# Vision transformer tower with per-token head attention and expert-choice MoE layer

A Trainium2 kernel in raw Bass, and a series of changes to it. Each change is traced through the code, then its result is given.

The kernel embeds 1184 tokens as ten tiles of 128, then runs every tile through normalisation, attention among the 16 heads of each token, an MLP and a final normalisation. Each engine executes its own program in an `nc.Block()`. The tensor, scalar, vector and GPSIMD queues each work through turns that mix steps of tiles from s-2 to s+2, partly in `Fori` loops. After the tiles, the kernel runs a shared expert, a 30-round threshold search that picks tokens for each of 16 experts, and the experts themselves, whose rows are gathered and scattered by indirect DMA. Only counting semaphores order the engines, with `Step.times` turning a tile number into the count to wait for.

## The inputs

The reference program's inputs, by name, type and shape:

~~~text
x: float32 [32, 3, 96, 96]
L0_tok_W: float32 [256, 768]
L0_tok_b: float32 [256]
L0_tok_class_token: float32 [1, 1, 256]
L0_tok_pos_embedding: float32 [1, 37, 256]
L0_attn_ln1_w: float32 [256]
L0_attn_ln1_b: float32 [256]
L0_attn_q_w: float32 [256, 256]
L0_attn_q_b: float32 [256]
L0_attn_k_w: float32 [256, 256]
L0_attn_k_b: float32 [256]
L0_attn_v_w: float32 [256, 256]
L0_attn_v_b: float32 [256]
L0_attn_o_w: float32 [256, 256]
L0_attn_o_b: float32 [256]
L0_attn_ln2_w: float32 [256]
L0_attn_ln2_b: float32 [256]
L0_attn_fc_w: float32 [1024, 256]
L0_attn_fc_b: float32 [1024]
L0_attn_proj_w: float32 [256, 1024]
L0_attn_proj_b: float32 [256]
L0_ffn_gate_w: float32 [16, 256]
L0_ffn_Wg: float32 [16, 1024, 256]
L0_ffn_Wu: float32 [16, 1024, 256]
L0_ffn_Wd: float32 [16, 256, 1024]
L0_ffn_Sg: float32 [512, 256]
L0_ffn_Su: float32 [512, 256]
L0_ffn_Sd: float32 [256, 512]
~~~

## The kernel

This version passes the check below. Parts that the changes do not touch are left out, as marked.

~~~python
from contextlib import ExitStack
import numpy as np
import concourse.bass as bass
from concourse import mybir
P = 128
IMAGES, GRID, PATCH_K = 32, 36, 768
SEQ = GRID + 1
T = IMAGES * SEQ
TILES = -(-T // P)
TP = TILES * P
D = 256
KC = D // P
TKC = PATCH_K // P
H, HD = 16, 16
HH = H // 2
MLP = 1024
MC = MLP // P
E = 16
C = int(T * 2.0 / E)
HC = C // 2
SH = 512
SC = SH // P
ROW = D + E
BASE = SEQ + 2
BITS = 30
NOWHERE = 4096.0
PAIRS = MC // 2
WGU = 2 * KC * MLP
WEX = WGU + MC * D
EPS = 1e-5
COL_LN1W, COL_LN1B, COL_LN2W, COL_LN2B, COL_FCB = 0, 2, 4, 6, 8
COLS = 16
B_QKV, B_O, B_PROJ, BIASES = 0, 3 * D, 4 * D, 5 * D
PARTS = (0, 32, 64)
BP = PARTS[-1] + 1
K_ID, K_TRI = 0, P
K_CHUNK = 2 * P
K_PART = K_CHUNK + TILES * E
K_LIM = K_PART + TILES * E
K_IOTA = K_LIM + TILES * E
KCOLS = K_IOTA + HC
# ... lines 42 to 45 left out
ALU = mybir.AluOpType
ACT = mybir.ActivationFunctionType
AX = mybir.AxisListType.X
class Step:
    def __init__(self, i, c):
        self.i, self.c, self.par = i, c, c % 2
    @property
    def n(self):
        return self.i * 2 + self.c
    @property
    def half(self):
        return self.i + self.c // 2
    def off(self, k):
        return Step(self.i, self.c + k)
    def times(self, per, plus):
        return self.i * (2 * per) + (self.c * per + plus)
def vit_tower(nc, patches, sel, wtok, base, wqkv, bias, wo, wfc, wproj, cols, gate,
              wsh, wsd, wex, consts, out):
    with ExitStack() as ctx:
        def sb(name, shape, dt=F32):
            return ctx.enter_context(nc.sbuf_tensor(name, shape, dt))
        def sem(name):
            return ctx.enter_context(nc.semaphore(name))
        bank = [ctx.enter_context(nc.psum_tensor(f"bank{n}", [P, 512], F32)) for n in range(8)]
        ps_tok, ps_tr, ps_qk, ps_v, ps_o = bank[0], bank[1], bank[2], bank[3], bank[4]
        ps_fc, ps_proj = (bank[5], bank[6]), bank[7]
        ps_num = bank[0][:, D:D + HH * HD]
        ps_xn, ps_y = bank[3][:, D:2 * D], bank[7][:, D:2 * D]
        ps_logit, ps_count, ps_prefix, ps_slot = bank[0], bank[1], bank[0], bank[1][:, E:5 * E]
        ps_shared = (bank[2], bank[3], bank[5], bank[6])
        ps_sd = [bank[b][:, h * D:(h + 1) * D] for b in (4, 7, 5, 6) for h in range(2)]
        ps_gate, ps_up, ps_down = (bank[2], bank[5]), (bank[3], bank[6]), (bank[4], bank[7])
        ps_xt, ps_ot = bank[0], bank[1]
        rows = nc.dram_tensor("token_rows", (TP, ROW), F32).ap()
        kst = sb("kst", [P, KCOLS])
        ident = kst[:, K_ID:K_ID + P]
        colc = sb("colc", [P, COLS])
        nhalf = sb("nhalf", [P, 1])
        tri_b = sb("tri_b", [P, P], BF16)
        ones_b = sb("ones_b", [P, P], BF16)
        wtok_s = sb("wtok_s", [P, TKC, D])
        base_s = sb("base_s", [BASE, D])
        wqkv_s = sb("wqkv_s", [P, KC, 3 * D])
        bias_s = sb("bias_s", [BP, BIASES], BF16)
        wo_s = sb("wo_s", [P, KC, D])
        wfc_s = sb("wfc_s", [P, KC, MLP])
        wproj_s = sb("wproj_s", [P, MC, D])
        gate_s = sb("gate_s", [P, KC, E])
        wsh_s = sb("wsh_s", [P, KC, 2 * SH])
        wsd_s = sb("wsd_s", [P, SC, D])
        wex_s = [sb(f"wex_s{b}", [P, WEX]) for b in range(2)]
        patch_s = [sb(f"patch_s{b}", [P, TKC, P]) for b in range(2)]
        sel_s = [sb(f"sel_s{b}", [BASE, P]) for b in range(2)]
        h_all = sb("h_all", [P, TILES, D])
        x_all = sb("x_all", [P, TILES, D])
        hx = sb("hx", [P, D])
        stats = sb("stats", [P, 3, 6])
        mv = sb("mv", [P, 3, 2])
        tmp = sb("tmp", [P, 6])
        rstd = sb("rstd", [P, 4])
        xh = [sb(f"xh{b}", [P, D]) for b in range(2)]
        x2 = [sb(f"x2{b}", [P, D]) for b in range(2)]
        y_s = [sb(f"y_s{b}", [P, D]) for b in range(2)]
        xnT = sb("xnT", [P, KC, P])
        x2T = sb("x2T", [P, KC, P])
        attnT = sb("attnT", [P, KC, P])
        hidT = sb("hidT", [P, MC, P])
        neg = sb("neg", [P, 2 * D])
        expo = sb("expo", [P, 2 * D])
        qk = [sb(f"qk{b}", [P, 2 * D]) for b in range(2)]
        vx = [sb(f"vx{b}", [P, HD, H]) for b in range(2)]
        scratch = sb("scratch", [P, SC * TP])
        prod = [scratch[:, g * HH * D:(g + 1) * HH * D] for g in range(2)]
        raw, rest = (scratch[0:BP, x * BIASES:(x + 1) * BIASES] for x in range(2))
        qkt = sb("qkt", [P, H, H])
        num = sb("num", [P, HH, HD])
        den = sb("den", [P, H])
        rden = sb("rden", [P, H])
        attn = sb("attn", [P, D])
        yT = sb("yT", [P, KC, TP])
        mx = sb("mx", [P, TILES])
        score = sb("score", [P, TILES, E])
        sums = sb("sums", [P, TILES])
        cand = sb("cand", [P, E], I32)
        flip = sb("flip", [P, E], I32)
        cmp = sb("cmp", [P, TILES, E], BF16)
        ge = sb("ge", [P, TILES, 2, E], BF16)
        gef = sb("gef", [P, 2, TILES, E])
        pos = sb("pos", [P, TILES, E])
        pos2 = sb("pos2", [P, TILES, E])
        cgt = sb("cgt", [P, E])
        onehot = [sb(f"onehot{b}", [P, TILES, 2, HC], BF16) for b in range(2)]
        digits = sb("digits", [P, TILES, E, 4], BF16)
        slotf = sb("slotf", [HC, E, 4])
        warm = sb("warm", [1, 2])
        slot = sb("slot", [HC, E, 2], U32)
        gel_sh = sb("gel_sh", [P, 512])
        hshT = scratch[:].rearrange("p (m t) -> p m t", m=SC)
        o_init = [sb(f"o_init{b}", [P, D]) for b in range(2)]
        slot_g = [sb(f"slot_g{b}_{k}", [HC, 1], U32) for b in range(2) for k in range(2)]
        slot_s = [sb(f"slot_s{b}_{k}", [HC, 1], U32) for b in range(2) for k in range(2)]
        weight = [sb(f"weight{b}_{k}", [HC, 1]) for b in range(2) for k in range(2)]
        xg = [sb(f"xg{b}_{k}", [HC, ROW]) for b in range(2) for k in range(2)]
        taken = 0
        def part(n):
            nonlocal taken
            taken += n
            assert taken <= SC * TP
            return scratch[:, taken - n:taken]
        xgT = [part(KC * C).rearrange("p (k c) -> p k c", k=KC) for _ in range(2)]
        gel = [part(2 * C) for _ in range(2)]
        hexT = part(MC * C).rearrange("p (m c) -> p m c", m=MC)
        eoT = part(KC * C).rearrange("p (k c) -> p k c", k=KC)
        eo = [part(D)[0:HC] for _ in range(4)]
        w_in = {n: sem(f"in_{n}") for n in ("bias", "consts", "tok", "qkv", "o", "fc", "proj", "moe")}
        patch_in = [sem(f"patch_in{b}") for b in range(2)]
        gu_in = [sem(f"gu_in{b}") for b in range(2)]
        dn_in = [sem(f"dn_in{b}") for b in range(2)]
        y_out = [sem(f"y_out{b}") for b in range(2)]
        score_out = sem("score_out")
        init_out = [sem(f"init_out{b}") for b in range(2)]
        ones_made, casts_made, bias_made = sem("ones_made"), sem("casts_made"), sem("bias_made")
        tok_done, h_copied = sem("tok_done"), sem("h_copied")
        a_stats, a_rstd, x0_made, xh_made = sem("a_stats"), sem("a_rstd"), sem("x0_made"), sem("xh_made")
        xh_turned, xnT_made = sem("xh_turned"), sem("xnT_made")
        qk_done, v_done, neg_made, exp_made, v_made = sem("qk_done"), sem("v_done"), sem("neg_made"), sem("exp_made"), sem("v_made")
        qk_made, attn_made = sem("qk_made"), sem("attn_made")
        prod_made, num_done = sem("prod_made"), sem("num_done")
        attn_turned, attnT_made, o_done = sem("attn_turned"), sem("attnT_made"), sem("o_done")
        x1_made, c_stats, c_rstd, x2_made = sem("x1_made"), sem("c_stats"), sem("c_rstd"), sem("x2_made")
        x2_turned, x2T_made = sem("x2_turned"), sem("x2T_made")
        fc_done, hid_made = sem("fc_done"), sem("hid_made")
        proj_done, hx_made, h2_made = sem("proj_done"), sem("hx_made"), sem("h2_made")
        f_stats, f_rstd, y_made = sem("f_stats"), sem("f_rstd"), sem("y_made")
        y_turned, yT_made = sem("y_turned"), sem("yT_made")
        v_passed, p_passed = sem("v_passed"), sem("p_passed")
        v_chain, p_chain = sem("v_chain"), sem("p_chain")
        logits_done, centred, exps_made, scores_made = sem("logits_done"), sem("centred"), sem("exps_made"), sem("scores_made")
        cmp_made, counted = sem("cmp_made"), sem("counted")
        split_made, prefixed = sem("split_made"), sem("prefixed")
        digits_made, hot_made, slots_done, slots_made = sem("digits_made"), sem("hot_made"), sem("slots_done"), sem("slots_made")
        sgu_done, sgel_made, shid_made = sem("sgu_done"), sem("sgel_made"), sem("shid_made")
        sd_done, init_made = sem("sd_done"), sem("init_made")
        slot_copied = sem("slot_copied")
        row_in = [sem(f"row_in{b}") for b in range(2)]
        x_turned, xgT_made = sem("x_turned"), sem("xgT_made")
        egu_done, egel_made, ehid_made = sem("egu_done"), sem("egel_made"), sem("ehid_made")
        down_done, eoT_made, e_turned, eo_made = sem("down_done"), sem("eoT_made"), sem("e_turned"), sem("eo_made")
        scattered, weight_made = sem("scattered"), sem("weight_made")
        block = ctx.enter_context(nc.Block())
        SPAN = 2 * P
        SHARED = [(lo, m) for lo in range(0, TP, SPAN) for m in range(SC)]
        EARLY = 3
        FILL = [4 * (len(SHARED) - EARLY) * r // BITS for r in range(BITS + 1)]
        HIDE = {r: [j for j in range(EARLY, len(SHARED))
                    if min(q for q in range(BITS) if FILL[q + 1] >= 4 * (j - EARLY + 1)) + 2 == r]
                for r in range(BITS + 2)}
        @block.sync
        def _(sp):
            def load_patch(s):
                sp.dma_start(patch_s[s.par][:], patches[s.n]).then_inc(patch_in[s.par], 16)
                sp.dma_start(sel_s[s.par][:], sel[s.n]).then_inc(patch_in[s.par], 16)
# ... lines 208 to 214 left out
            def load_gu(s, e):
                sp.dma_start(wex_s[s.par][:, 0:WGU], wex[e, :, 0:WGU]).then_inc(gu_in[s.par], 16)
            def load_dn(s, e):
                sp.dma_start(wex_s[s.par][:, WGU:WEX], wex[e, :, WGU:WEX]).then_inc(dn_in[s.par], 16)
            def store_y(s):
                sp.wait_ge(y_made, s.times(1, 1))
                sp.dma_start(rows[bass.ds(s.n * P, P), 0:D], y_s[s.par][:]).then_inc(y_out[s.par], 16)
            def next_patch(s):
                sp.wait_ge(tok_done, s.times(1, -1))
                load_patch(s)
# ... lines 225 to 253 left out
        def _(gp):
            gp.memset(bias_s[:], 0.0)
            gp.memset(nhalf[:], -0.5)
            gp.memset(ones_b[:], 1.0)
            gp.memset(warm[:], 0.0).then_inc(ones_made, 1)
            gp.wait_ge(ones_made, 1)
            def inverse_root(k, var, base_count):
                gp.sem_inc(p_passed, 1)
                gp.tensor_scalar(tmp[:, k:k + 1], var, EPS, None, ALU.add).then_inc(p_chain, 1)
                gp.wait_ge(p_chain, base_count(1))
                return gp.tensor_tensor(rstd[:, k:k + 1], tmp[:, k:k + 1], nhalf[:], ALU.pow)
            def norm_c(s, at):
                gp.wait_ge(c_stats, s.times(1, 1))
                inverse_root(1, mv[:, 1, 1:2], at).then_inc(c_rstd, 1)
            def norm_a(s, at):
                gp.wait_ge(a_stats, s.times(1, 1))
                gp.wait_ge(xh_made, s.times(1, 0))
                inverse_root(0, mv[:, 0, 1:2], at).then_inc(p_chain, 1)
                gp.wait_ge(p_chain, at(2))
                gp.tensor_tensor(tmp[:, 4:5], rstd[:, 0:1], rstd[:, 0:1], ALU.mult).then_inc(p_chain, 1)
                gp.wait_ge(p_chain, at(3))
                gp.tensor_tensor(tmp[:, 5:6], tmp[:, 4:5], mv[:, 0, 1:2], ALU.mult).then_inc(p_chain, 1)
                gp.wait_ge(p_chain, at(4))
                inverse_root(3, tmp[:, 5:6], lambda k: at(4 + k)).then_inc(a_rstd, 1)
            def norm_f(s, at):
                gp.wait_ge(f_stats, s.times(1, 1))
                inverse_root(2, mv[:, 2, 1:2], at).then_inc(f_rstd, 1)
            def sum_hx(s):
                gp.wait_ge(x1_made, s.times(1, 1))
                gp.wait_ge(h2_made, s.times(1, 0))
                gp.tensor_tensor(hx[:], h_all[:, s.n, :], x_all[:, s.n, :], ALU.add).then_inc(hx_made, 1)
            for t in range(3):
                norm_a(Step(0, t), lambda k, t=t: 5 * t + k)
            def turn(s):
                at = lambda k: s.times(7, 8 + k)
                norm_c(s.off(-1), at)
                sum_hx(s.off(-1))
                norm_a(s.off(2), lambda k: at(1 + k))
                norm_f(s.off(-1), lambda k: at(6 + k))
            with gp.Fori(0, 3) as i:
                turn(Step(i, 1))
                turn(Step(i, 2))
            turn(Step(0, 7))
            count = 8 + 7 * 8
            for c in (TILES - 2, TILES - 1, TILES):
# ... lines 299 to 320 left out
                    gp.indirect_dma_start(out, bass.IndirectOffsetOnAxis(slot_s[b][:], 0), eo[b], None,
                                          compute_op=ALU.add).then_inc(scattered, 16)
            for b in range(2):
                gp.wait_ge(y_out[b], 16 * TILES // 2)
            gp.wait_ge(score_out, 16)
            gather(Step(0, 0), True)
            gather(Step(0, 1), True)
            for b in range(2):
                gp.wait_ge(init_out[b], 16 * TILES // 2)
            with gp.Fori(0, E // 2 - 1) as i:
                for u in (1, 2):
                    gather(Step(i, u + 1), False)
                    scatter(Step(i, u - 1))
            scatter(Step(0, E - 2))
            scatter(Step(0, E - 1))
            gp.wait_ge(scattered, 32 * E)
        @block.scalar
        def _(act):
            for q in PARTS:
                act.dma_start(raw[q:q + 1, :], bias).then_inc(w_in["bias"], 16)
            act.dma_start(kst[:], consts).then_inc(w_in["consts"], 16)
            act.dma_start(colc[:], cols).then_inc(w_in["consts"], 16)
            act.dma_start(wqkv_s[:], wqkv).then_inc(w_in["qkv"], 16)
            def copy_h(s):
                act.wait_ge(tok_done, s.times(1, 1))
                act.activation(h_all[:, s.n, :], ps_tok[:, 0:D], ACT.Copy).then_inc(h_copied, 1)
            def scale_xh(s):
                act.wait_ge(x0_made, s.times(1, 1))
                act.activation(xh[s.par][:], x_all[:, s.n, :], ACT.Copy, scale=rstd[:, 3:4]).then_inc(xh_made, 1)
            def affine(dst, src, w, b):
                for k in range(KC):
                    last = act.activation(dst[:, k, :], src[:, k * P:(k + 1) * P], ACT.Identity,
                                          scale=colc[:, w + k:w + k + 1], bias=colc[:, b + k:b + k + 1])
                return last
            def turn_xn(s):
                act.wait_ge(xh_turned, s.times(1, 1))
                affine(xnT, ps_xn, COL_LN1W, COL_LN1B).then_inc(xnT_made, 1)
            def negate_qk(s):
                act.wait_ge(qk_done, s.times(1, 1))
                act.wait_ge(qk_made, s.times(1, 0))
                act.activation(neg[:], ps_qk[:], ACT.Relu, scale=-1.0).then_inc(neg_made, 1)
            def exp_qk(s):
                act.wait_ge(neg_made, s.times(1, 1))
                act.activation(expo[:], neg[:], ACT.Exp, scale=-1.0).then_inc(exp_made, 1)
            def copy_v(s):
                act.wait_ge(v_done, s.times(1, 1))
                act.activation(vx[s.par][:].rearrange("p e h -> p (e h)"), ps_v[:, 0:D], ACT.Copy).then_inc(v_made, 1)
            def turn_attn(s):
                act.wait_ge(attn_turned, s.times(1, 1))
                act.activation(attnT[:].rearrange("p k t -> p (k t)"), ps_tr[:, 0:D], ACT.Copy).then_inc(attnT_made, 1)
            def turn_x2(s):
                act.wait_ge(x2_turned, s.times(1, 1))
                affine(x2T, ps_tr, COL_LN2W, COL_LN2B).then_inc(x2T_made, 1)
            def gelu(s):
                for g in range(2):
                    act.wait_ge(fc_done, s.times(2, g + 1))
                    for k in range(4):
                        m = 4 * g + k
                        last = act.activation(hidT[:, m, :], ps_fc[g][:, k * P:(k + 1) * P], ACT.Gelu,
                                              bias=colc[:, COL_FCB + m:COL_FCB + m + 1])
                    last.then_inc(hid_made, 1)
            def turn_y(s):
                act.wait_ge(y_turned, s.times(1, 1))
                act.activation(yT[:, :, bass.ds(s.n * P, P)], ps_y.rearrange("p (k t) -> p k t", k=KC),
                               ACT.Copy).then_inc(yT_made, 1)
            act.wait_ge(w_in["consts"], 32)
            copy_h(Step(0, 0))
            scale_xh(Step(0, 0))
            copy_h(Step(0, 1))
            turn_xn(Step(0, 0))
            negate_qk(Step(0, 0))
            exp_qk(Step(0, 0))
            copy_v(Step(0, 0))
            scale_xh(Step(0, 1))
            turn_xn(Step(0, 1))
            def load_exp():
                act.activation(warm[:, 1:2], warm[:, 0:1], ACT.Exp)
            def turn(s, older, prev, nxt, third):
                if nxt:
                    load_exp()
                    negate_qk(s.off(1))
                if prev:
                    turn_attn(s.off(-1))
                if older:
                    turn_y(s.off(-2))
                if nxt:
                    exp_qk(s.off(1))
                    copy_v(s.off(1))
                if prev:
                    turn_x2(s.off(-1))
                if third:
                    copy_h(s.off(2))
                if prev:
                    gelu(s.off(-1))
                if third:
                    scale_xh(s.off(2))
                    turn_xn(s.off(2))
            def gelu_shared(j):
                act.wait_ge(sgu_done, j + 1)
                if j >= 2:
                    act.wait_ge(shid_made, j - 1)
                act.activation(gel_sh[:, (j % 2) * SPAN:(j % 2 + 1) * SPAN], ps_shared[j % 4][:, 0:SPAN],
                               ACT.Gelu).then_inc(sgel_made, 1)
            turn(Step(0, 0), False, False, True, True)
            turn(Step(0, 1), False, True, True, True)
            with act.Fori(0, 3) as i:
                turn(Step(i, 2), True, True, True, True)
                turn(Step(i, 3), True, True, True, True)
            turn(Step(0, 8), True, True, True, False)
            turn(Step(0, 9), True, True, False, False)
            s9 = Step(0, TILES - 1)
            turn_attn(s9)
            turn_y(Step(0, TILES - 2))
            gelu_shared(0)
            gelu_shared(1)
            turn_x2(s9)
            gelu(s9)
            gelu_shared(2)
            load_exp()
            turn_y(s9)
            act.wait_ge(centred, 1)
            act.activation(score[:], score[:], ACT.Exp).then_inc(exps_made, 1)
            for j in range(EARLY, len(SHARED)):
                gelu_shared(j)
            def turn_x(s):
                act.wait_ge(x_turned, s.times(1, 1))
                act.activation(xgT[s.par].rearrange("p k c -> p (k c)"), ps_xt[:, 0:KC * C],
                               ACT.Copy).then_inc(xgT_made, 1)
            def gelu_e(s, p):
                act.wait_ge(egu_done, s.times(PAIRS, p + 1))
                act.activation(gel[p % 2], ps_gate[p % 2][:, 0:2 * C], ACT.Gelu).then_inc(egel_made, 1)
            def copy_eoT(s):
                act.wait_ge(down_done, s.times(1, 1))
                for k in range(KC):
                    last = act.activation(eoT[:, k, :], ps_down[k][:, 0:C], ACT.Copy)
                last.then_inc(eoT_made, 1)
            def expert(s, first, last):
                gelu_e(s, 0)
                if not first:
                    copy_eoT(s.off(-1))
                gelu_e(s, 1)
                gelu_e(s, 2)
                if not last:
                    turn_x(s.off(1))
                gelu_e(s, 3)
            turn_x(Step(0, 0))
            expert(Step(0, 0), True, False)
            with act.Fori(0, E // 2 - 1) as i:
                expert(Step(i, 1), False, False)
                expert(Step(i, 2), False, False)
            expert(Step(0, E - 1), False, True)
            copy_eoT(Step(0, E - 1))
        @block.vector
        def _(ve):
            ve.wait_ge(w_in["bias"], 16 * len(PARTS))
            ve.wait_ge(ones_made, 1)
# ... lines 477 to 495 left out
            def heads(ap, g):
                return ap.rearrange("p (h d) -> p h d", d=HD)[:, g * HH:(g + 1) * HH]
            def qk_product(s, g):
                q = heads(qk[s.par][:, 0:D], g).unsqueeze(2).to_broadcast([P, HH, H, HD])
                k = qk[s.par][:, D:2 * D].rearrange("p (j d) -> p j d", d=HD).unsqueeze(1).to_broadcast([P, HH, H, HD])
                ve.tensor_tensor(prod[g].rearrange("p (h j d) -> p h j d", h=HH, j=H), q, k, ALU.mult).then_inc(v_chain, 1)
            def qk_sum(s, g, at):
                ve.wait_ge(v_chain, at)
                ve.tensor_reduce(qkt[:, g * HH:(g + 1) * HH, :], prod[g].rearrange("p (h j d) -> p h j d", h=HH, j=H),
                                 AX, ALU.add).then_inc(v_chain, 1)
# ... lines 506 to 511 left out
            def v_product(s, at):
                ve.wait_ge(v_chain, at)
                a = qkt[:, 0:HH, :].unsqueeze(2).to_broadcast([P, HH, HD, H])
                v = vx[s.par][:].unsqueeze(1).to_broadcast([P, HH, HD, H])
                ve.tensor_tensor(prod[0].rearrange("p (h e j) -> p h e j", h=HH, e=HD), a, v, ALU.mult).then_inc(v_chain, 1)
            def v_sum(s, at):
                ve.wait_ge(v_chain, at)
                ve.tensor_reduce(num[:], prod[0].rearrange("p (h e j) -> p h e j", h=HH, e=HD), AX, ALU.add).then_inc(v_chain, 1)
            def divide(s, g, src):
                return ve.tensor_tensor(heads(attn[:], g), src, rden[:, g * HH:(g + 1) * HH].unsqueeze(2).to_broadcast([P, HH, HD]),
                                        ALU.mult)
            def a_moments(s, at):
                ve.wait_ge(h_copied, s.times(1, 1))
                moments(0, h_all[:, s.n, :], at, a_stats)
            def a_scale(s):
                ve.wait_ge(a_rstd, s.times(1, 1))
                ve.wait_ge(a_stats, s.times(1, 1))
                ve.tensor_scalar(x_all[:, s.n, :], h_all[:, s.n, :], mv[:, 0, 0:1], rstd[:, 0:1],
                                 ALU.subtract, ALU.mult).then_inc(x0_made, 1)
            def c_moments(s, at):
                ve.wait_ge(o_done, s.times(1, 1))
                ve.tensor_tensor(x_all[:, s.n, :], ps_o[:, 0:D], x_all[:, s.n, :], ALU.add).then_inc(x1_made, 1)
                ve.wait_ge(x1_made, s.times(1, 1))
                moments(1, x_all[:, s.n, :], at, c_stats)
            def c_scale(s):
                ve.wait_ge(c_rstd, s.times(1, 1))
                ve.wait_ge(c_stats, s.times(1, 1))
                ve.tensor_scalar(x2[s.par][:], x_all[:, s.n, :], mv[:, 1, 0:1], rstd[:, 1:2],
                                 ALU.subtract, ALU.mult).then_inc(x2_made, 1)
# ... lines 541 to 553 left out
            def combine(s):
                ve.wait_ge(exp_made, s.times(1, 1))
                ve.scalar_tensor_tensor(qk[s.par][:], ps_qk[:], 0.0, expo[:], ALU.max, ALU.add).then_inc(qk_made, 1)
# ... lines 557 to 561 left out
            CHAIN = 11
            def turn(s, at, prev, nxt, third):
                n = 0
                def gain():
                    nonlocal n
                    n += 1
                    return at(n)
                ve.wait_ge(qk_made, s.times(1, 1))
                qk_product(s, 1)
                product1 = gain()
                qk_product(s, 0)
                product0 = gain()
                if prev:
                    c_moments(s.off(-1), lambda k, n=n: at(n + k))
                    gain()
                qk_sum(s, 1, product1)
                sum1 = gain()
                if prev:
                    c_scale(s.off(-1))
                qk_sum(s, 0, product0)
                sum0 = gain()
                v_product_pe(s, sum1)
                if third:
                    a_moments(s.off(2), lambda k, n=n: at(n + k))
                    gain()
                ve.wait_ge(v_chain, sum0)
                ve.tensor_reduce(den[:], qkt[:], AX, ALU.add).then_inc(v_chain, 1)
                summed = gain()
                if nxt:
                    combine(s.off(1))
                if third:
                    a_scale(s.off(2))
                v_product(s, sum0)
                product0 = gain()
                ve.wait_ge(v_chain, summed)
                ve.reciprocal(rden[:], den[:]).then_inc(v_chain, 1)
                gain()
                v_sum(s, product0)
                done = gain()
                if prev:
                    f_moments(s.off(-1), lambda k, n=n: at(n + k))
                    gain()
                ve.wait_ge(v_chain, done)
                divide(s, 0, num[:])
                if prev:
                    f_scale(s.off(-1), not isinstance(s.n, int) or s.n >= 3)
                ve.wait_ge(num_done, s.times(1, 1))
                divide(s, 1, ps_num.rearrange("p (h e) -> p h e", e=HD)).then_inc(attn_made, 1)
                return n
            chain = 2
            chain += turn(Step(0, 0), lambda k: 2 + k, False, True, True)
            assert chain == CHAIN
            at = lambda s: lambda k: s.times(CHAIN, k)
            for c in (1, 2):
                turn(Step(0, c), at(Step(0, c)), True, True, True)
            with ve.Fori(0, 2) as i:
                for c in (3, 4):
                    turn(Step(i, c), at(Step(i, c)), True, True, True)
            turn(Step(0, 7), at(Step(0, 7)), True, True, True)
            chain = CHAIN * 8
            chain += turn(Step(0, 8), lambda k: CHAIN * 8 + k, True, True, False)
            chain += turn(Step(0, 9), lambda k, c=chain: c + k, True, False, False)
            def shared_hidden(j):
                lo, m = SHARED[j]
                ve.wait_ge(sgel_made, j + 1)
                ve.tensor_tensor(hshT[:, m, lo:lo + SPAN], ps_shared[j % 4][:, SPAN:2 * SPAN],
                                 gel_sh[:, (j % 2) * SPAN:(j % 2 + 1) * SPAN], ALU.mult).then_inc(shid_made, 1)
# ... lines 629 to 637 left out
            def link(ins):
                nonlocal chain
                chain += 1
                ins.then_inc(v_chain, 1)
                ve.wait_ge(v_chain, chain)
# ... lines 643 to 654 left out
            def shared_out(t):
                ve.wait_ge(sd_done, (t | 1) + 1)
                if t >= 2:
                    ve.wait_ge(init_out[t % 2], 16 * (t // 2))
                ve.tensor_tensor(o_init[t % 2][:], ps_sd[t % 8], h_all[:, t, :], ALU.add).then_inc(init_made, 1)
# ... lines 660 to 696 left out
            def hot(q):
                if q >= 2:
                    ve.wait_ge(slots_done, q - 1)
                a = pos[:, :, 2 * q:2 * q + 2].unsqueeze(3).to_broadcast([P, TILES, 2, HC])
                ve.tensor_tensor(onehot[q % 2][:], a, iota, ALU.is_equal).then_inc(hot_made, 1)
# ... lines 702 to 707 left out
            def copy_slot(s):
                for k in range(2):
                    ve.tensor_copy(slot_g[2 * s.par + k][:], slot[:, s.n, k:k + 1]).then_inc(slot_copied, 1)
# ... lines 711 to 720 left out
            def hidden(s, p):
                ve.wait_ge(egel_made, s.times(PAIRS, p + 1))
                ve.tensor_tensor(hexT[:, 2 * p:2 * p + 2, :].rearrange("p m c -> p (m c)"),
                                 ps_up[p % 2][:, 0:2 * C], gel[p % 2], ALU.mult).then_inc(ehid_made, 1)
# ... lines 725 to 773 left out
        def _(pe):
            def turn_two(dst, src, done):
                for k in range(KC):
                    last = pe.transpose(dst[:, k * P:(k + 1) * P], src[:, k * P:(k + 1) * P], ident)
                last.then_inc(done, 1)
            def add_bias(dst, lo, n):
                pe.matmul(dst[:, 0:n], ones_b[0:BP, :], bias_s[:, lo:lo + n], start=True, stop=False)
            def embed(s, part=None):
                cut = TKC // 2
                if part != 1:
                    pe.wait_ge(patch_in[s.par], s.half * 32 + 32)
                    if not (isinstance(s.n, int) and s.n == 0):
                        pe.wait_ge(h_copied, s.times(1, 0))
                    pe.matmul(ps_tok[:, 0:D], sel_s[s.par][:], base_s[:], start=True, stop=False)
                for k in range(cut if part == 1 else 0, cut if part == 0 else TKC):
                    last = pe.matmul(ps_tok[:, 0:D], patch_s[s.par][:, k, :], wtok_s[:, k, :], start=False, stop=(k == TKC - 1))
                if part != 0:
                    last.then_inc(tok_done, 1)
            def turn_xh(s):
                pe.wait_ge(xh_made, s.times(1, 1))
                if not (isinstance(s.n, int) and s.n == 0):
                    pe.wait_ge(v_made, s.times(1, 0))
                turn_two(ps_xn, xh[s.par], xh_turned)
            def project_qk(s):
                pe.wait_ge(xnT_made, s.times(1, 1))
                if not (isinstance(s.n, int) and s.n == 0):
                    pe.wait_ge(qk_made, s.times(1, 0))
                add_bias(ps_qk, B_QKV, 2 * D)
                for k in range(KC):
                    last = pe.matmul(ps_qk[:], xnT[:, k, :], wqkv_s[:, k, 0:2 * D], start=False, stop=(k == KC - 1))
                last.then_inc(qk_done, 1)
            def project_v(s):
                add_bias(ps_v, B_QKV + 2 * D, D)
                for k in range(KC):
                    last = pe.matmul(ps_v[:, 0:D], xnT[:, k, :], wqkv_s[:, k, 2 * D:3 * D], start=False, stop=(k == KC - 1))
                last.then_inc(v_done, 1)
            def turn_attn(s):
                pe.wait_ge(attn_made, s.times(1, 1))
                turn_two(ps_tr, attn, attn_turned)
            def project_attn(s):
                pe.wait_ge(attnT_made, s.times(1, 1))
                if not (isinstance(s.n, int) and s.n == 0):
                    pe.wait_ge(x1_made, s.times(1, 0))
                add_bias(ps_o, B_O, D)
                for k in range(KC):
                    last = pe.matmul(ps_o[:, 0:D], attnT[:, k, :], wo_s[:, k, :], start=False, stop=(k == KC - 1))
                last.then_inc(o_done, 1)
            def turn_x2(s):
                pe.wait_ge(x2_made, s.times(1, 1))
                turn_two(ps_tr, x2[s.par], x2_turned)
            def mlp(s):
                pe.wait_ge(x2T_made, s.times(1, 1))
                for m in range(MC):
                    for k in range(KC):
                        last = pe.matmul(ps_fc[m // 4][:, (m % 4) * P:(m % 4 + 1) * P], wfc_s[:, k, m * P:(m + 1) * P],
                                         x2T[:, k, :], start=(k == 0), stop=(k == KC - 1))
                    if m % 4 == 3:
                        last.then_inc(fc_done, 1)
            def project_mlp(s):
                if not (isinstance(s.n, int) and s.n == 0):
                    pe.wait_ge(h2_made, s.times(1, 0))
                    pe.wait_ge(yT_made, s.times(1, 0))
                add_bias(ps_proj, B_PROJ, D)
                for m in range(MC):
                    if m % 4 == 0:
                        pe.wait_ge(hid_made, s.times(2, m // 4 + 1))
                    last = pe.matmul(ps_proj[:, 0:D], hidT[:, m, :], wproj_s[:, m, :], start=False, stop=(m == MC - 1))
                last.then_inc(proj_done, 1)
            def turn_y(s):
                pe.wait_ge(y_made, s.times(1, 1))
                turn_two(ps_y, y_s[s.par], y_turned)
            def sum_values(s):
                pe.wait_ge(prod_made, s.times(1, 1))
                pe.wait_ge(h_copied, TILES if isinstance(s.n, int) and s.n > TILES - 3 else s.times(1, 3))
                n = HH * HD
                for j in range(H):
                    last = pe.matmul(ps_num, ident, prod[1][:, j * n:(j + 1) * n], start=(j == 0), stop=(j == H - 1))
                last.then_inc(num_done, 1)
            pe.wait_ge(w_in["tok"], 32)
            embed(Step(0, 0))
            embed(Step(0, 1))
            pe.wait_ge(w_in["consts"], 32)
            turn_xh(Step(0, 0))
            pe.wait_ge(bias_made, 9)
            pe.wait_ge(w_in["qkv"], 16)
            project_qk(Step(0, 0))
            project_v(Step(0, 0))
            turn_xh(Step(0, 1))
            def turn(s, older, prev, nxt, third):
                if nxt:
                    project_qk(s.off(1))
                if prev:
                    turn_attn(s.off(-1))
                if older:
                    turn_y(s.off(-2))
                if nxt:
                    project_v(s.off(1))
                if prev:
                    project_attn(s.off(-1))
                if third:
                    embed(s.off(2), 0)
                if prev:
                    turn_x2(s.off(-1))
                if third:
                    embed(s.off(2), 1)
                if prev:
                    mlp(s.off(-1))
                    project_mlp(s.off(-1))
                if third:
                    turn_xh(s.off(2))
                sum_values(s)
            turn(Step(0, 0), False, False, True, True)
            pe.wait_ge(w_in["o"], 16)
            pe.wait_ge(w_in["fc"], 16)
            pe.wait_ge(w_in["proj"], 16)
            turn(Step(0, 1), False, True, True, True)
            with pe.Fori(0, 3) as i:
                turn(Step(i, 2), True, True, True, True)
                turn(Step(i, 3), True, True, True, True)
            turn(Step(0, 8), True, True, True, False)
            turn(Step(0, 9), True, True, False, False)
            def shared_gate_up(j):
                lo, m = SHARED[j]
                if j >= 4:
                    pe.wait_ge(shid_made, j - 3)
                for x in range(2):
                    for k in range(KC):
                        last = pe.matmul(ps_shared[j % 4][:, x * SPAN:(x + 1) * SPAN],
                                         wsh_s[:, k, x * SH + m * P:x * SH + (m + 1) * P], yT[:, k, lo:lo + SPAN],
                                         start=(k == 0), stop=(k == KC - 1))
                        if x == 1 and k == KC - 1:
                            last.then_inc(sgu_done, 1)
                        yield
            def logits(t):
                for k in range(KC):
                    last = pe.matmul(ps_logit[:, t * E:(t + 1) * E], yT[:, k, t * P:(t + 1) * P], gate_s[:, k, :],
                                     start=(k == 0), stop=(k == KC - 1))
                return last
            s9 = Step(0, TILES - 1)
            turn_attn(s9)
            turn_y(Step(0, TILES - 2))
            project_attn(s9)
            pe.wait_ge(w_in["moe"], 48)
            for j in range(2):
                for _ in shared_gate_up(j):
                    pass
            turn_x2(s9)
            mlp(s9)
            project_mlp(s9)
            for _ in shared_gate_up(2):
                pass
            for t in range(TILES - 1):
                logits(t)
            turn_y(s9)
            pe.wait_ge(yT_made, TILES)
            logits(TILES - 1).then_inc(logits_done, 1)
            def shared_down(t):
                if t >= 8:
                    pe.wait_ge(init_made, 2)
                for m in range(SC):
                    last = pe.matmul(ps_sd[t % 8], hshT[:, m, t * P:(t + 1) * P], wsd_s[:, m, :],
                                     start=(m == 0), stop=(m == SC - 1))
                last.then_inc(sd_done, 1)
            filler = (step for j in range(EARLY, len(SHARED)) for step in shared_gate_up(j))
            for r in range(BITS):
                pe.wait_ge(cmp_made, r + 1)
                for t in range(TILES):
                    last = pe.matmul(ps_count[:, 0:E], ones_b[:], cmp[:, t, :], start=(t == 0), stop=(t == TILES - 1))
                last.then_inc(counted, 1)
                for _ in range(FILL[r + 1] - FILL[r]):
                    next(filler)
            pe.wait_ge(split_made, 2)
            pe.wait_ge(casts_made, 1)
            n = 2 * E
            g = ge[:].rearrange("p t k e -> p (t k e)")
            pe.matmul(ps_prefix[:, 0:TILES * n], tri_b[:], g, start=True, stop=False)
            for t in range(TILES - 1):
                left = TILES - 1 - t
# ... lines 952 to 1047 left out
    def chunks(w):
        return np.ascontiguousarray(w.T.reshape(-1, P, w.shape[0]).transpose(1, 0, 2))
# ... lines 1050 to 1074 left out
    def expert_chunks(w):
        e, o, k = w.shape
        return w.transpose(0, 2, 1).reshape(e, k // P, P, o).transpose(0, 2, 1, 3).reshape(e, P, -1)
# ... lines 1078 to 1088 left out
_ORDER = ["patches", "sel", "wtok", "base", "wqkv", "bias", "wo", "wfc", "wproj", "cols", "gate",
          "wsh", "wsd", "wex", "consts"]
def kernel(**inputs):
# ... lines 1092 to 1095 left out
    args = [nc.dram_tensor(f"in_{n}", laid[n].shape, mybir.dt.from_np(laid[n].dtype), kind="ExternalInput").ap()
            for n in _ORDER]
    args.append(nc.dram_tensor("out_rows", (TP, D), F32, kind="ExternalOutput").ap())
# ... lines 1099 to 1102 left out
~~~

## The check

Each version is built for the chip and then run in the instruction-level simulator with its race detector on. The run must end, and the outputs must be finite and agree with the reference within bounds. A version can fail by a data race (a PSUM bank conflict among them), a semaphore race, a deadlock, NaN or inf, wrong values, a read of memory that it has not written, or a refusal by the build. The simulator fills memory that was never written with NaN and refuses most reads of bytes that still belong to an earlier tile.

## Change 1, to the kernel above

~~~diff
--- before.py
+++ after.py
@@ -355,11 +355,10 @@
             def turn_xn(s):
                 act.wait_ge(xh_turned, s.times(1, 1))
                 affine(xnT, ps_xn, COL_LN1W, COL_LN1B).then_inc(xnT_made, 1)
-            def negate_qk(s):
+            def parts_qk(s):
                 act.wait_ge(qk_done, s.times(1, 1))
                 act.wait_ge(qk_made, s.times(1, 0))
                 act.activation(neg[:], ps_qk[:], ACT.Relu, scale=-1.0).then_inc(neg_made, 1)
-            def exp_qk(s):
                 act.wait_ge(neg_made, s.times(1, 1))
                 act.activation(expo[:], neg[:], ACT.Exp, scale=-1.0).then_inc(exp_made, 1)
             def copy_v(s):
@@ -388,23 +387,16 @@
             scale_xh(Step(0, 0))
             copy_h(Step(0, 1))
             turn_xn(Step(0, 0))
-            negate_qk(Step(0, 0))
-            exp_qk(Step(0, 0))
+            parts_qk(Step(0, 0))
             copy_v(Step(0, 0))
             scale_xh(Step(0, 1))
-            turn_xn(Step(0, 1))
-            def load_exp():
-                act.activation(warm[:, 1:2], warm[:, 0:1], ACT.Exp)
-            def turn(s, older, prev, nxt, third):
+            def turn(s, prev, nxt, third):
                 if nxt:
-                    load_exp()
-                    negate_qk(s.off(1))
+                    turn_xn(s.off(1))
                 if prev:
                     turn_attn(s.off(-1))
-                if older:
-                    turn_y(s.off(-2))
                 if nxt:
-                    exp_qk(s.off(1))
+                    parts_qk(s.off(1))
                     copy_v(s.off(1))
                 if prev:
                     turn_x2(s.off(-1))
@@ -414,29 +406,29 @@
                     gelu(s.off(-1))
                 if third:
                     scale_xh(s.off(2))
-                    turn_xn(s.off(2))
+                if prev:
+                    turn_y(s.off(-1))
             def gelu_shared(j):
                 act.wait_ge(sgu_done, j + 1)
                 if j >= 2:
                     act.wait_ge(shid_made, j - 1)
                 act.activation(gel_sh[:, (j % 2) * SPAN:(j % 2 + 1) * SPAN], ps_shared[j % 4][:, 0:SPAN],
                                ACT.Gelu).then_inc(sgel_made, 1)
-            turn(Step(0, 0), False, False, True, True)
-            turn(Step(0, 1), False, True, True, True)
+            turn(Step(0, 0), False, True, True)
             with act.Fori(0, 3) as i:
-                turn(Step(i, 2), True, True, True, True)
-                turn(Step(i, 3), True, True, True, True)
-            turn(Step(0, 8), True, True, True, False)
-            turn(Step(0, 9), True, True, False, False)
+                turn(Step(i, 1), True, True, True)
+                turn(Step(i, 2), True, True, True)
+            turn(Step(0, 7), True, True, True)
+            turn(Step(0, 8), True, True, False)
+            turn(Step(0, 9), True, False, False)
             s9 = Step(0, TILES - 1)
             turn_attn(s9)
-            turn_y(Step(0, TILES - 2))
             gelu_shared(0)
             gelu_shared(1)
             turn_x2(s9)
             gelu(s9)
             gelu_shared(2)
-            load_exp()
+            act.activation(warm[:], warm[:], ACT.Exp)
             turn_y(s9)
             act.wait_ge(centred, 1)
             act.activation(score[:], score[:], ACT.Exp).then_inc(exps_made, 1)
@@ -858,18 +850,17 @@
             pe.wait_ge(w_in["qkv"], 16)
             project_qk(Step(0, 0))
             project_v(Step(0, 0))
-            turn_xh(Step(0, 1))
-            def turn(s, older, prev, nxt, third):
+            def turn(s, prev, nxt, third):
+                if nxt:
+                    turn_xh(s.off(1))
+                if prev:
+                    turn_attn(s.off(-1))
                 if nxt:
                     project_qk(s.off(1))
                 if prev:
-                    turn_attn(s.off(-1))
-                if older:
-                    turn_y(s.off(-2))
+                    project_attn(s.off(-1))
                 if nxt:
                     project_v(s.off(1))
-                if prev:
-                    project_attn(s.off(-1))
                 if third:
                     embed(s.off(2), 0)
                 if prev:
@@ -879,19 +870,19 @@
                 if prev:
                     mlp(s.off(-1))
                     project_mlp(s.off(-1))
-                if third:
-                    turn_xh(s.off(2))
                 sum_values(s)
-            turn(Step(0, 0), False, False, True, True)
+                if prev:
+                    turn_y(s.off(-1))
+            turn(Step(0, 0), False, True, True)
             pe.wait_ge(w_in["o"], 16)
             pe.wait_ge(w_in["fc"], 16)
             pe.wait_ge(w_in["proj"], 16)
-            turn(Step(0, 1), False, True, True, True)
             with pe.Fori(0, 3) as i:
-                turn(Step(i, 2), True, True, True, True)
-                turn(Step(i, 3), True, True, True, True)
-            turn(Step(0, 8), True, True, True, False)
-            turn(Step(0, 9), True, True, False, False)
+                turn(Step(i, 1), True, True, True)
+                turn(Step(i, 2), True, True, True)
+            turn(Step(0, 7), True, True, True)
+            turn(Step(0, 8), True, True, False)
+            turn(Step(0, 9), True, False, False)
             def shared_gate_up(j):
                 lo, m = SHARED[j]
                 if j >= 4:
@@ -911,7 +902,6 @@
                 return last
             s9 = Step(0, TILES - 1)
             turn_attn(s9)
-            turn_y(Step(0, TILES - 2))
             project_attn(s9)
             pe.wait_ge(w_in["moe"], 48)
             for j in range(2):
~~~

The change moves `turn_xh` and `turn_xn` to the next turn and `turn_y` to the end of the turn before, merges `negate_qk` and `exp_qk` into `parts_qk`, and replaces `load_exp` with one in-place Exp on `warm`. Two things are to be checked: whether the reordered waits on the scalar and tensor engines form no cycle, and whether `xnT` and `ps_xn` are overwritten only after their last readers finish.

In turn `s` the tensor queue opens with `turn_xh(s.off(1))`, which waits for `xh_made` >= s+2 and `v_made` >= s+1. Their sources, `scale_xh` of tile s+1 and `copy_v` of tile s, stand in scalar turn s-1, or ahead of all turns when s is 0. `project_qk` waits for `turn_xn(s.off(1))`, the first scalar step, and for `combine` of tile s in vector turn s-1. `project_attn` needs scalar `turn_attn`, which precedes `parts_qk`. `parts_qk` and `copy_v` need `project_qk` and `project_v`, which precede tensor `turn_x2`. `turn_y` ends both turns, behind the tensor and scalar steps that the vector queue needs before it reaches `f_scale`, and `f_scale` stands ahead of the `num_done` wait. The waits that the move touches all point back, so no cycle forms.

`xnT` of tile s is last read by `project_v`, whose final matmul raises `v_done`. `copy_v` waits for that before the scalar queue reaches the next `turn_xn`, and the TensorE page of the Trainium skill says MATMULs complete in program order. `ps_xn` is read by `affine`, which raises `xnT_made`; `project_qk` waits for it before the next `turn_xh`. `ps_v` shares `bank[3]`, and the `v_made` wait covers it.

Verdict: it passes the check.

Result: the version passed the check.

## Change 2, to the kernel above

~~~diff
--- before.py
+++ after.py
@@ -137,7 +137,7 @@
         onehot = [sb(f"onehot{b}", [P, TILES, 2, HC], BF16) for b in range(2)]
         digits = sb("digits", [P, TILES, E, 4], BF16)
         slotf = sb("slotf", [HC, E, 4])
-        warm = sb("warm", [1, 2])
+        warm = sb("warm", [1, 1])
         slot = sb("slot", [HC, E, 2], U32)
         gel_sh = sb("gel_sh", [P, 512])
         hshT = scratch[:].rearrange("p (m t) -> p m t", m=SC)
@@ -394,7 +394,7 @@
             scale_xh(Step(0, 1))
             turn_xn(Step(0, 1))
             def load_exp():
-                act.activation(warm[:, 1:2], warm[:, 0:1], ACT.Exp)
+                act.activation(warm[:], warm[:], ACT.Exp)
             def turn(s, older, prev, nxt, third):
                 if nxt:
                     load_exp()
~~~

The change shrinks `warm` from two columns to one and makes `load_exp` apply Exp to that column in place on each call. Two things are to be checked: whether each `load_exp` call's read of `warm` is ordered after the previous call's write, and whether the value in `warm` stays finite through all the calls.

Every `load_exp` call sits on the scalar queue. In a turn it is followed by `negate_qk(s.off(1))`, and `exp_qk` then waits for `neg_made`, which that later activation raises. The PSUM page of the Trainium skill says the ScalarE queue is a strict FIFO, so the write to `warm` is finished before the next turn's call reads it. Each call therefore takes the previous call's result as its input.

`gp.memset(warm[:], 0.0)` starts the column at 0, and nothing resets it afterwards. `load_exp` runs in every turn with `nxt` true, which is turns 0 to 8, and once more after the turns: ten calls. The first leaves 1, the second about 2.718, the third about 15.15 and the fourth about 3.81 million. Exp overflows fp32 above about 88.7, so the fifth call, in turn 4, writes infinity to `warm`.

No printed line other than `load_exp` reads `warm`, so by those lines the outputs would not be harmed. The check still rejects the inf that the activation produces.

Verdict: it produces NaN or inf.

Result: the version produced NaN or inf.

~~~text
NonfiniteError: dt.float32@warm_set:[[1, 1], [1, 1]]_acted has 1 nonfinite elements, 100%
~~~

## Change 3, to the kernel above

~~~diff
--- before.py
+++ after.py
@@ -394,7 +394,7 @@
             scale_xh(Step(0, 1))
             turn_xn(Step(0, 1))
             def load_exp():
-                act.activation(warm[:, 1:2], warm[:, 0:1], ACT.Exp)
+                act.activation(warm[:], warm[:], ACT.Exp)
             def turn(s, older, prev, nxt, third):
                 if nxt:
                     load_exp()
~~~

The change makes `load_exp` read and write both columns of `warm` in place, where it had read column 0 and written column 1. Two things are to be checked: whether repeated application of Exp leaves `warm` finite through the last call, and whether every `load_exp` call is ordered after the write to `warm` made by the call before it.

`gp.memset(warm[:], 0.0)` sets both columns to 0 once. The old `load_exp` read column 0 and wrote column 1, so its input was 0 on every call. Now `act.activation(warm[:], warm[:], ACT.Exp)` overwrites its own input. There are ten calls: one in each of turns 0 to 8, where `nxt` is true, and one before the last `turn_y(s9)`. Both columns go 0, 1, 2.718, 15.15, then about 3.81 million after the fourth call. Exp overflows fp32 above about 88.7, so the fifth call, in turn 4, turns both columns into infinity.

The order between calls is sound, which makes the growth certain. Within a turn `exp_qk` waits for `neg_made`, raised by an activation queued behind `load_exp`, and the ScalarE queue is a strict FIFO. Each call therefore reads the previous result.

The infinity stays in a scratch buffer that no other printed line reads, so by those lines the output rows are not touched; the check's bar on inf is what breaks.

Verdict: it produces NaN or inf.

Result: the version produced NaN or inf.

~~~text
NonfiniteError: dt.float32@warm_set:[[2, 1], [1, 2]]_acted has 2 nonfinite elements, 100%
~~~

## Change 4, on top of change 1

~~~diff
--- before.py
+++ after.py
@@ -137,7 +137,7 @@
         onehot = [sb(f"onehot{b}", [P, TILES, 2, HC], BF16) for b in range(2)]
         digits = sb("digits", [P, TILES, E, 4], BF16)
         slotf = sb("slotf", [HC, E, 4])
-        warm = sb("warm", [1, 2])
+        warm = sb("warm", [1, 1])
         slot = sb("slot", [HC, E, 2], U32)
         gel_sh = sb("gel_sh", [P, 512])
         hshT = scratch[:].rearrange("p (m t) -> p m t", m=SC)
~~~

The change shrinks the `warm` buffer from two columns to one and leaves every instruction as it was. Two things are to be checked: whether every remaining access to `warm` stays inside its single column, and whether the memset of `warm` on GPSIMD is ordered before the scalar engine's in-place Exp on it.

The printed code names `warm` in three places: its declaration, `gp.memset(warm[:], 0.0)` and `act.activation(warm[:], warm[:], ACT.Exp)`. Both instructions take the whole buffer with `[:]`, so each now covers one fp32 element, 4 bytes on one partition, and neither indexes column 1. The version it starts from has no `load_exp` with column slices. The Exp is issued once, after `gelu_shared(2)`, so it turns 0 into 1 and the value stays finite.

The memset carries `.then_inc(ones_made, 1)`. The GPSIMD page of the Trainium skill states that an instruction completes only when all eight cores are done, with the written data landed in SBUF. The vector program passes `ve.wait_ge(ones_made, 1)` before any `a_scale` can raise `x0_made`. The scalar program's `scale_xh(Step(0, 0))` waits for `x0_made` >= 1 ahead of all its turns, and the Exp on `warm` comes after those turns in the same queue. The chain memset, `ones_made`, `x0_made`, Exp is therefore closed, and the Exp reads a written column.

Verdict: it passes the check.

Result: the version passed the check.
